# A change to a kernel

A Trainium2 kernel in Tile for eight cores. Each change is traced through the code before it is run; then its result is given, and at the end why.

## The inputs

From the reference program:

~~~python
kernel_name = 'mk_adj_resnorm_d2_adj_r2_051084'
~~~

The reference program's inputs, by name, type and shape, before any split over the cores:

~~~text
x: bfloat16 [128, 128, 512]
adj: bfloat16 [128, 128, 128]
L0_gnn_Wq: bfloat16 [512, 512]
L0_gnn_Wk: bfloat16 [512, 512]
L0_gnn_Wv: bfloat16 [512, 512]
L0_gnn_Wo: bfloat16 [512, 512]
L1_gnn_router_w: bfloat16 [512, 4]
L1_gnn_router_b: bfloat16 [4]
L1_gnn_expert_w: bfloat16 [4, 512, 512]
L1_gnn_bn_gamma: bfloat16 [4, 512]
L1_gnn_bn_beta: bfloat16 [4, 512]
~~~

## The kernel

This version passes the check below.

~~~python
from contextlib import nullcontext
from concourse import mybir
import concourse.bass as bass
from concourse.masks import make_identity
from concourse.libnrt import PhysicalAddress, logical_to_physical_core_id
from concourse.replica_groups import get_dma_mask_from_physical
F32 = mybir.dt.float32
BF = mybir.dt.bfloat16
I32 = mybir.dt.int32
ACT = mybir.ActivationFunctionType
OP = mybir.AluOpType
AX = mybir.AxisListType
NB = 16
G = 4
NH = 16
HD = 32
D = 512
N = 128
PIECES = (1,) * 16
SCALE = D ** -0.5
GROUPS = [list(range(8))]
def input_shard_spec():
    c = ("core_a", "core_b", "hbm")
    return {"x": (c, None, None), "adj": (c, None, None)}
def kernel(tc, ins, outs):
    nc = tc.nc
    x_d, adj_d, out_d = ins["x"], ins["adj"], outs[0]
    with tc.sbuf_pool(name="per", bufs=1) as per:
        x1 = [per.tile([128, D], BF, name=f"x1_{b}") for b in range(NB)]
        ob = [per.tile([128, D], BF, name=f"ob_{b}") for b in range(NB)]
        ident = per.tile([128, 128], BF, name="ident")
        make_identity(nc, ident[:])
        idx_i = per.tile([128, NB], I32, name="idx_i")
        stat_sb = per.tile([128, 37], F32, name="stat_sb")
        flag = per.tile([1, 1], I32, name="flag")
        gam = per.tile([128, 4, 4], BF, name="gam")
        bet = per.tile([128, 4, 4], BF, name="bet")
        gat = per.tile([128, 8, 37], F32, name="gat")
        eps = per.tile([128, 1], F32, name="eps")
        nc.gpsimd.memset(eps[:], 1e-5)
        nc.gpsimd.memset(stat_sb[:], 0.0)
        for safe in (False, True):
            if safe:
                rv = nc.values_load(flag[0:1, 0:1], min_val=0, max_val=1)
            with tc.If(rv != 0) if safe else nullcontext():
                phase1(tc, nc, ins, x1, ob, ident, idx_i, stat_sb, gam, bet, gat, safe)
                phase2(tc, nc, out_d, x1, ob, ident, idx_i, gam, bet, gat, eps, None if safe else flag)
def phase1(tc, nc, ins, x1, ob, ident, idx_i, stat_sb, gam, bet, gat, safe):
    x_d, adj_d = ins["x"], ins["adj"]
    with (
        tc.sbuf_pool(name="c1", bufs=1) as c1,
        tc.sbuf_pool(name="wk", bufs=2) as wk,
        tc.sbuf_pool(name="sm", bufs=4) as sm,
        tc.psum_pool(name="pw", bufs=7) as pw,
        tc.psum_pool(name="pst", bufs=1) as pst,
    ):
        xs = []
        adj = []
        wn = {}
        wT = {}
        for nm in ("Wq", "Wk", "Wv", "Wo"):
            wn[nm] = c1.tile([128, 4, D], BF, name=f"n{nm}")
            wT[nm] = c1.tile([128, 4, D], BF, name=f"t{nm}")
        ew = c1.tile([128, 4 * 4 * D], BF, name="ew")
        rw = c1.tile([128, 4, 4], BF, name="rw")
        rb = c1.tile([128, 4], BF, name="rb")
        io4 = c1.tile([128, G, 4], F32, name="io4")
        mhalf = c1.tile([128, 1], F32, name="mhalf")
        o128 = c1.tile([128, 1], BF, name="o128")
        ohall = c1.tile([128, NB, 4], BF, name="ohall")
        rbm = c1.tile([128, 4], BF, name="rbm")
        o1 = c1.tile([128, 128], BF, name="o1")
        vt = [c1.tile([128, NH, HD + 1], BF, name=f"v{i}") for i in range(4)]
        adj_all = c1.tile([128, NB, N], BF, name="adj_all")
        def load_x(g):
            t = c1.tile([128, G, D], BF, name=f"x_{g}")
            sl = slice(g * G, g * G + G)
            if g == 0:
                for i in range(G):
                    nc.sync.dma_start(out=t[:, i, :], in_=x_d[i])
            else:
                nc.sync.dma_start(out=t[:], in_=x_d[sl].rearrange("b n d -> n b d"))
            nc.sync.dma_start(out=adj_all[:, sl, :], in_=adj_d[sl].rearrange("b n m -> n b m"))
            for i in range(G):
                xs.append(t[:, i, :])
                adj.append(adj_all[:, g * G + i, :])
        def load_w(nm, eng):
            for c in range(4):
                eng.dma_start(out=wn[nm][:, c, :], in_=ins["L0_gnn_" + nm][c * 128:(c + 1) * 128, :])
        load_w("Wq", nc.scalar)
        load_x(0)
        load_w("Wk", nc.scalar)
        load_x(1)
        load_w("Wv", nc.scalar)
        load_w("Wo", nc.scalar)
        with nc.allow_non_contiguous_dma("small parameter loads"):
            nc.sync.dma_start(out=rw[:], in_=ins["L1_gnn_router_w"].rearrange("(c p) e -> p c e", p=128))
            nc.sync.dma_start(out=rb[:], in_=ins["L1_gnn_router_b"][:].partition_broadcast(128))
        load_x(2)
        load_x(3)
        for e in range(4):
            nc.sync.dma_start(out=ew[:, e * 2048:(e + 1) * 2048].rearrange("p (c k) -> p c k", c=4),
                              in_=ins["L1_gnn_expert_w"][e].rearrange("(c p) k -> p c k", p=128))
        with nc.allow_non_contiguous_dma("small parameter loads"):
            for e in range(4):
                nc.sync.dma_start(out=gam[:, e, :], in_=ins["L1_gnn_bn_gamma"][e].rearrange("(c p) -> p c", p=128))
                nc.sync.dma_start(out=bet[:, e, :], in_=ins["L1_gnn_bn_beta"][e].rearrange("(c p) -> p c", p=128))
        nc.gpsimd.memset(mhalf[:], -0.5)
        nc.gpsimd.memset(o128[:], 1.0 / 128)
        for v in vt:
            nc.gpsimd.memset(v[:, :, HD:HD + 1], 1.0)
        for g in range(G):
            for e in range(4):
                nc.gpsimd.memset(io4[:, g, e:e + 1], float(e - 4))
        nc.gpsimd.memset(o1[:], 1.0)
        nc.gpsimd.tensor_scalar(out=rbm[:], in0=rb[:], scalar1=1.0 / 128, scalar2=None, op0=OP.mult)
        def transpose_w(nm, oc):
            pt = pw.tile([128, 4, 128], BF, name="pt", tag="w")
            for ic in range(4):
                nc.tensor.transpose(pt[:, ic, :], wn[nm][:, oc, ic * 128:(ic + 1) * 128], ident[:])
            nc.vector.tensor_copy(wT[nm][:, :, oc * 128:(oc + 1) * 128], pt[:])
        st = pst.tile([128, 4, 2, 4], F32, name="st")
        aT = c1.tile([128, NB, N], BF, name="aT")
        rsall = c1.tile([128, NB, NH], F32, name="rsall")
        E = c1.tile([128, NB, N], BF, name="E")
        xaT, qT, kT, pt_, ot_, zT_ = {}, {}, {}, {}, {}, {}
        def xT(b):
            g, i = divmod(b, G)
            if i == 0:
                xaT[g] = wk.tile([128, 4, G * N], BF, name="xaT", bufs=3)
            pt = pw.tile([128, 4, N], BF, name="pt", tag="w")
            for c in range(4):
                nc.tensor.transpose(pt[:, c, :], xs[b][:, c * 128:(c + 1) * 128], ident[:])
            nc.vector.tensor_copy(xaT[g][:, :, i * N:(i + 1) * N], pt[:])
        def adjT(g):
            sl = slice(g * G, g * G + G)
            pt = pw.tile([128, G, N], BF, name="pt", tag="w")
            for i in range(G):
                nc.tensor.transpose(pt[:, i, :], adj[g * G + i], ident[:])
            nc.vector.tensor_copy(aT[:, sl, :], pt[:])
            nc.scalar.activation(E[:, sl, :], aT[:, sl, :], ACT.Exp, scale=2.0)
        def qk(g, c, which):
            dst, nm = ((qT, "Wq"), (kT, "Wk"))[which]
            if c == 0:
                dst[g] = wk.tile([128, 4, G * N], BF, name="qT" if which == 0 else "kT")
            pp = pw.tile([128, D], F32, name="pp", tag="w")
            for k in range(4):
                nc.tensor.matmul(pp[:], wT[nm][:, k, c * 128:(c + 1) * 128], xaT[g][:, k, :], start=(k == 0), stop=(k == 3))
            nc.scalar.copy(dst[g][:, c, :], pp[:])
        def vproj(b):
            g, i = divmod(b, G)
            v = vt[b % 4]
            pv = pw.tile([128, D], F32, name="pv", tag="w")
            for k in range(4):
                nc.tensor.matmul(pv[:], xaT[g][:, k, i * N:(i + 1) * N], wT["Wv"][:, k, :], start=(k == 0), stop=(k == 3))
            nc.scalar.copy(v[:, :, 0:HD], pv[:].rearrange("p (h d) -> p h d", h=NH))
        def scores(b):
            g, i = divmod(b, G)
            sl = slice(i * N, (i + 1) * N)
            s4 = [pw.tile([128, 4, N], F32, name=f"s{j}", tag="w") for j in range(4)]
            for c in range(4):
                for j in range(4):
                    pr = slice(32 * j, 32 * j + 32)
                    nc.tensor.matmul(s4[j][:, c, :], kT[g][pr, c, sl], qT[g][pr, c, sl], start=True, stop=True, skip_group_check=True)
            p = pt_[b] = wk.tile([128, NH, N], BF, name="p", bufs=3)
            for j in range(4):
                nc.scalar.activation(p[:, j * 4:j * 4 + 4, :], s4[j][:], ACT.Exp, scale=SCALE)
            for half in range(2):
                hs = slice(half * 8, half * 8 + 8)
                nc.vector.tensor_tensor(out=p[:, hs, :], in0=p[:, hs, :], in1=E[:, b, :].unsqueeze(1).to_broadcast([128, 8, N]), op=OP.mult)
        def pv(b):
            p, v = pt_[b], vt[b % 4]
            ot = ot_[b] = wk.tile([128, NH, HD], BF, name="ot")
            for hf in range(2):
                o = pw.tile([128, 8, HD + 1], F32, name="o", tag="w")
                for q in range(8):
                    h = hf * 8 + q
                    nc.tensor.matmul(o[:, q, :], p[:, (h % 4) * 4 + h // 4, :], v[:, h, :], start=True, stop=True, skip_group_check=True)
                rs = rsall[:, b, hf * 8:hf * 8 + 8].unsqueeze(2)
                nc.vector.reciprocal(rs, o[:, :, HD:HD + 1])
                nc.vector.tensor_tensor(out=ot[:, hf * 8:hf * 8 + 8, :], in0=o[:, :, 0:HD], in1=rs.to_broadcast([128, 8, HD]), op=OP.mult)
        def oTr(b):
            otf = ot_[b][:].rearrange("p h d -> p (h d)")
            po = pw.tile([128, 4, N], BF, name="po", tag="w")
            for c in range(4):
                nc.tensor.transpose(po[:, c, :], otf[:, c * 128:(c + 1) * 128], ident[:])
            oT = ot_[b] = wk.tile([128, 4, N], BF, name="oT")
            nc.vector.tensor_copy(oT[:], po[:])
        def wo_ln(b, act=False, pe_res=False):
            oT = ot_[b]
            pa = pw.tile([128, D], F32, name="pa", tag="w")
            if pe_res:
                nc.tensor.matmul(pa[:], ident[:], xs[b], start=True, stop=False)
            for c in range(4):
                nc.tensor.matmul(pa[:], oT[:, c, :], wT["Wo"][:, c, :], start=(c == 0 and not pe_res), stop=(c == 3))
            if pe_res:
                h_ = pa
            else:
                h_ = wk.tile([128, D], F32, name="h_")
                nc.vector.tensor_tensor(out=h_[:], in0=pa[:], in1=xs[b], op=OP.add)
            bs = sm.tile([128, 6], F32, name="bs")
            nc.vector.bn_stats(bs[:], h_[:])
            mv = sm.tile([128, 2], F32, name="mv")
            nc.vector.bn_aggr(mv[:], bs[:])
            ve = sm.tile([128, 1], F32, name="ve")
            nc.gpsimd.tensor_scalar(out=ve[:], in0=mv[:, 1:2], scalar1=1e-5, scalar2=None, op0=OP.add)
            rstd = sm.tile([128, 1], F32, name="rstd")
            nc.gpsimd.tensor_tensor(out=rstd[:], in0=ve[:], in1=mhalf[:], op=OP.pow)
            if act:
                nm = sm.tile([128, 1], F32, name="nm")
                nc.vector.tensor_scalar(out=nm[:], in0=mv[:, 0:1], scalar1=rstd[:], scalar2=-1.0, op0=OP.mult, op1=OP.mult)
                nc.scalar.activation(x1[b][:], h_[:], ACT.Identity, scale=rstd[:], bias=nm[:])
            else:
                nc.vector.tensor_scalar(out=x1[b][:], in0=h_[:], scalar1=mv[:, 0:1], scalar2=rstd[:], op0=OP.subtract, op1=OP.mult)
        def attn_safe(b):
            g, i = divmod(b, G)
            sl = slice(i * N, (i + 1) * N)
            v = vt[b % 4]
            ot = ot_[b] = wk.tile([128, NH, HD], BF, name="ot")
            a2 = wk.tile([128, N], F32, name="a2", bufs=1)
            nc.vector.tensor_scalar(out=a2[:], in0=adj[b], scalar1=2.0, scalar2=None, op0=OP.mult)
            for j in range(4):
                s4 = pw.tile([128, 4, N], F32, name="s4", tag="w")
                pr = slice(32 * j, 32 * j + 32)
                for c in range(4):
                    nc.tensor.matmul(s4[:, c, :], qT[g][pr, c, sl], kT[g][pr, c, sl], start=True, stop=True, skip_group_check=True)
                lg = wk.tile([128, 4, N], F32, name="lg", bufs=1)
                nc.vector.scalar_tensor_tensor(out=lg[:], in0=s4[:], scalar=SCALE, in1=a2[:].unsqueeze(1).to_broadcast([128, 4, N]),
                                               op0=OP.mult, op1=OP.add)
                mx = sm.tile([128, 4, 1], F32, name="mx_s")
                mn = sm.tile([128, 4, 1], F32, name="mn_s")
                nc.vector.tensor_reduce(out=mx[:], in_=lg[:], axis=AX.X, op=OP.max)
                nc.vector.tensor_reduce(out=mn[:], in_=lg[:], axis=AX.X, op=OP.min)
                nc.vector.tensor_tensor(out=lg[:], in0=lg[:], in1=mx[:].to_broadcast([128, 4, N]), op=OP.subtract)
                nc.vector.tensor_tensor(out=mx[:], in0=mx[:], in1=mn[:], op=OP.subtract)
                nz = sm.tile([128, 4, 1], F32, name="nz_s")
                nc.vector.tensor_scalar(out=nz[:], in0=mn[:], scalar1=0.0, scalar2=None, op0=OP.not_equal)
                nc.vector.tensor_scalar(out=mx[:], in0=mx[:], scalar1=0.0, scalar2=None, op0=OP.not_equal)
                nc.vector.tensor_tensor(out=nz[:], in0=nz[:], in1=mx[:], op=OP.max)
                pe_ = wk.tile([128, 4, N], BF, name="pe_", bufs=1)
                nc.scalar.activation(pe_[:], lg[:], ACT.Exp)
                sr = sm.tile([128, 4, 1], F32, name="sr_s")
                nc.vector.tensor_reduce(out=sr[:], in_=pe_[:], axis=AX.X, op=OP.add)
                nc.vector.reciprocal(sr[:], sr[:])
                nc.vector.tensor_tensor(out=sr[:], in0=sr[:], in1=nz[:], op=OP.mult)
                pT = pw.tile([128, 4, N], BF, name="pT", tag="w")
                for c in range(4):
                    nc.tensor.transpose(pT[:, c, :], pe_[:, c, :], ident[:])
                ps = wk.tile([128, 4, N], BF, name="ps", bufs=1)
                nc.vector.tensor_copy(ps[:], pT[:])
                o = pw.tile([128, 4, HD + 1], F32, name="o_s", tag="w")
                for c in range(4):
                    nc.tensor.matmul(o[:, c, :], ps[:, c, :], v[:, c * 4 + j, :], start=True, stop=True, skip_group_check=True)
                nc.vector.tensor_tensor(out=ot[:].rearrange("p (c j) d -> p j c d", j=4)[:, j], in0=o[:, :, 0:HD], in1=sr[:].to_broadcast([128, 4, HD]), op=OP.mult)
        def guard():
            bad = c1.tile([128, 2, NB * NH], F32, name="bad")
            rf = rsall[:].rearrange("p b h -> p (b h)")
            lo, hi = (1 - 1e-5) / 128, (1 + 1e-5) / 128
            nc.gpsimd.tensor_scalar(out=bad[:, 0, :], in0=rf, scalar1=2.0 ** -100, scalar2=2.0 ** 30, op0=OP.max, op1=OP.min)
            nc.gpsimd.tensor_scalar(out=bad[:, 1, :], in0=rf, scalar1=lo, scalar2=hi, op0=OP.max, op1=OP.min)
            nc.vector.tensor_tensor(out=bad[:, 0, :], in0=bad[:, 0, :], in1=rf, op=OP.not_equal)
            nc.vector.tensor_tensor(out=bad[:, 1, :], in0=bad[:, 1, :], in1=rf, op=OP.is_equal)
            b2 = sm.tile([128, 2], F32, name="b2")
            nc.vector.tensor_reduce(out=b2[:, 0:1], in_=bad[:], axis=AX.XY, op=OP.add)
            nc.vector.tensor_reduce(out=b2[:, 1:2], in_=amx[:], axis=AX.X, op=OP.max)
            nc.vector.tensor_scalar(out=b2[:, 1:2], in0=b2[:, 1:2], scalar1=13.5, scalar2=None, op0=OP.is_gt)
            nc.vector.tensor_tensor(out=b2[:, 0:1], in0=b2[:, 0:1], in1=b2[:, 1:2], op=OP.add)
            pf = pw.tile([1, 1], F32, name="pf", tag="w")
            nc.tensor.matmul(pf[:], b2[:, 0:1], o1f[:, 0:1], start=True, stop=True)
            nc.vector.tensor_copy(stat_sb[0:1, 36:37], pf[:])
        amx = c1.tile([128, NB // G], F32, name="amx")
        o1f = c1.tile([128, 128], F32, name="o1f")
        nc.gpsimd.memset(o1f[:], 1.0)
        def guard_E(g):
            nc.vector.tensor_reduce(out=amx[:, g:g + 1], in_=aT[:, g * G:g * G + G, :].rearrange("p b n -> p (b n)"),
                                    axis=AX.X, op=OP.max, apply_absolute_value=True)
        R = 2
        pr_, xh_ = {}, {}
        def rA(b0):
            pr = pr_[b0] = pw.tile([128, R, 8], F32, name="pr", tag="w")
            for i in range(R):
                for c in range(4):
                    nc.tensor.matmul(pr[:, i, c:c + 1], x1[b0 + i][:, c * 128:(c + 1) * 128], o128[:], start=True, stop=True, skip_group_check=True)
            pd = sm.tile([128, R, 4, 4], F32, name="pd")
            nc.vector.tensor_tensor(out=pd[:], in0=pr[:, :, 0:4].unsqueeze(2).to_broadcast([128, R, 4, 4]),
                                    in1=rw[:].rearrange("p c e -> p e c").unsqueeze(1).to_broadcast([128, R, 4, 4]), op=OP.mult)
            ps = xh_[b0] = sm.tile([128, R, 4], F32, name="ps")
            nc.vector.tensor_reduce(out=ps[:], in_=pd[:], axis=AX.X, op=OP.add)
        def rB(b0):
            pr = pr_[b0]
            nc.tensor.matmul(pr[:, :, 4:8], o1[:], rbm[:].unsqueeze(1).to_broadcast([128, R, 4]), start=True, stop=False, skip_group_check=True)
            nc.tensor.matmul(pr[:, :, 4:8], o1f[:], xh_[b0][:], start=False, stop=True, skip_group_check=True)
            sl = slice(b0, b0 + R)
            mx = sm.tile([128, R, 1], F32, name="mx")
            nc.vector.tensor_reduce(out=mx[:], in_=pr[:, :, 4:8], axis=AX.X, op=OP.max)
            eq = sm.tile([128, R, 4], F32, name="eq")
            nc.vector.tensor_tensor(out=eq[:], in0=pr[:, :, 4:8], in1=mx[:].to_broadcast([128, R, 4]), op=OP.is_ge)
            nc.vector.tensor_tensor(out=eq[:], in0=eq[:], in1=io4[:, 0:R, :], op=OP.mult)
            am = sm.tile([128, R, 1], F32, name="am")
            nc.vector.tensor_reduce(out=am[:], in_=eq[:], axis=AX.X, op=OP.min)
            nc.vector.tensor_scalar(out=idx_i[:, sl], in0=am[:].rearrange("p g o -> p (g o)"), scalar1=4.0, scalar2=3.0, op0=OP.add, op1=OP.min)
            nc.vector.tensor_tensor(out=ohall[:, sl, :], in0=io4[:, 0:R, :], in1=am[:].to_broadcast([128, R, 4]), op=OP.is_equal)
        def router(b0):
            rA(b0)
            rB(b0)
        def zt(b):
            pz = pw.tile([128, 4, N], F32, name="pz", tag="w")
            for c in range(4):
                nc.tensor.matmul(pz[:, c, :], x1[b][:, c * 128:(c + 1) * 128], aT[:, b, :], start=True, stop=True, skip_group_check=True)
            zT_[b] = wk.tile([128, 4, N], BF, name="zT", bufs=13)
            nc.scalar.copy(zT_[b][:], pz[:])
        def moe(b):
            ev = nc.tensor.value_load(idx_i[0:1, b:b + 1], min_val=0, max_val=3)
            pu = pw.tile([128, D], F32, name="pu", tag="w")
            for c in range(4):
                nc.tensor.matmul(pu[:], zT_[b][:, c, :], ew[:, bass.ds(ev * 2048 + c * 512, 512)], start=(c == 0), stop=(c == 3))
            sq = sq_[b] = wk.tile([128, D], BF, name="sq", bufs=7)
            if b < NB - 3:
                nc.scalar.copy(ob[b][:], pu[:])
                nc.scalar.activation(sq[:], ob[b][:], ACT.Square)
            else:
                nc.vector.tensor_copy(ob[b][:], pu[:])
                nc.scalar.activation(sq[:], pu[:], ACT.Square)
        sq_ = {}
        zero = c1.tile([128, 32], BF, name="zero")
        nc.gpsimd.memset(zero[:], 0.0)
        def stats(b):
            if b == 0:
                nc.tensor.matmul(st[:].rearrange("p c t e -> p (c t e)"), ident[:], zero[:], start=True, stop=False, skip_group_check=True)
            for q, src in enumerate((ob[b], sq_[b])):
                for c in range(4):
                    nc.tensor.matmul(st[:, c, q, :], src[:, c * 128:(c + 1) * 128], ohall[:, b, :], start=False, stop=(b == NB - 1),
                                     skip_group_check=True)
        def finish():
            nc.vector.tensor_reduce(out=stat_sb[:, 32:36], in_=ohall[:].rearrange("p b e -> p e b"), axis=AX.X, op=OP.add)
            nc.vector.tensor_copy(stat_sb[:, 0:32].rearrange("p (c t e) -> p c t e", c=4, t=2), st[:])
        def safe_order():
            for nm in ("Wq", "Wk", "Wv", "Wo"):
                for c in range(4):
                    transpose_w(nm, c)
            for g in range(NB // G):
                adjT(g)
                for i in range(G):
                    xT(g * G + i)
                for c in range(4):
                    qk(g, c, 0)
                    qk(g, c, 1)
                for b in range(g * G, g * G + G):
                    vproj(b)
                    attn_safe(b)
                    oTr(b)
                    wo_ln(b)
                    if b % R == R - 1:
                        router(b - R + 1)
                        for a in range(b - R + 1, b + 1):
                            zt(a)
                            moe(a)
                            stats(a)
        def warm(n):
            wz = c1.tile([128, D], BF, name="wz")
            nc.vector.memset(wz[:], 0.0)
            pd = pw.tile([128, D], F32, name="pd", tag="w")
            for _ in range(n):
                nc.tensor.matmul(pd[:], wz[:, 0:128], wz[:], start=True, stop=True, skip_group_check=True)
        def on(f, b, *a):
            if 0 <= b < NB:
                f(b, *a)
        def fast_order():
            warm(8)
            for c in range(4):
                xT(c)
                transpose_w("Wq", c)
            for c in range(4):
                qk(0, c, 0)
                transpose_w("Wk", c)
            for c in range(4):
                qk(0, c, 1)
                transpose_w("Wv", c)
            adjT(0)
            vproj(0)
            for c in range(4):
                transpose_w("Wo", c)
            for b in range(G, 2 * G):
                xT(b)
            LZ, LM = 3, 12
            for t in range(NB - 1):
                g, i = divmod(t, G)
                scores(t)
                if t < NB - G:
                    qk(g + 1, i, 0)
                else:
                    moe(t - LM)
                on(wo_ln, t - 2, t - 2 >= 10)
                on(pv, t - 1)
                on(vproj, t + 1)
                on(xT, t + 2 * G)
                if t < NB - G:
                    qk(g + 1, i, 1)
                if t >= LZ and (t - LZ) % R == R - 1:
                    router(t - LZ - R + 1)
                on(oTr, t - 1)
                if i == 2 and g < 3:
                    adjT(g + 1)
                on(zt, t - LZ)
                on(stats, t - LM - 1)
                if i == 3:
                    guard_E(g)
            scores(15)
            moe(3)
            wo_ln(13, True)
            stats(2)
            pv(14)
            moe(4)
            stats(3)
            oTr(14)
            pv(15)
            zt(12)
            moe(5)
            stats(4)
            guard_E(3)
            wo_ln(14, True, True)
            oTr(15)
            rA(12)
            zt(13)
            moe(6)
            stats(5)
            wo_ln(15, True, True)
            rB(12)
            for b in range(7, 9):
                moe(b)
                stats(b - 1)
            zt(14)
            guard()
            for b in range(9, 11):
                moe(b)
                stats(b - 1)
            rA(14)
            zt(15)
            moe(11)
            stats(10)
            rB(14)
            for b in range(12, 16):
                moe(b)
                stats(b - 1)
            stats(15)
        (safe_order if safe else fast_order)()
        with tc.collective(replica_groups=GROUPS, shared_outs=[gat[:]], sems=1, alternate_barrier_sems=safe) as cc:
            finish()
            inc = cc.remote_dma_broadcast_einops(gat[:], stat_sb[:], remote_sem=cc.sems[0], repeat="R p f -> S p R f")
            cc.wait_inc(cc.sems[0], inc, acquire=[gat[:]])
def phase2(tc, nc, out_d, x1, ob, ident, idx_i, gam, bet, gat, eps, flag):
    with (
        tc.sbuf_pool(name="c2", bufs=1) as c2,
        tc.sbuf_pool(name="land", bufs=1) as lp,
        tc.sbuf_pool(name="w2", bufs=3) as w2,
        tc.psum_pool(name="p2", bufs=1) as p2,
    ):
        land = [lp.tile([128, 7, w, D], BF, name=f"land{j}") for j, w in enumerate(PIECES)]
        evs = [None if b < 2 else nc.vector.value_load(idx_i[0:1, b:b + 1], min_val=0, max_val=3) for b in range(NB)]
        sums = c2.tile([128, 37], F32, name="sums")
        nc.vector.tensor_reduce(out=sums[:], in_=gat[:].rearrange("p r f -> p f r"), axis=AX.X, op=OP.add)
        rc = c2.tile([128, 4], F32, name="rc")
        nc.vector.tensor_scalar(out=rc[:], in0=sums[:, 32:36], scalar1=float(N), scalar2=1.0, op0=OP.mult, op1=OP.max)
        nc.vector.reciprocal(rc[:], rc[:])
        m_ = c2.tile([128, 4, 2, 4], F32, name="m_")
        nc.vector.tensor_tensor(out=m_[:].rearrange("p c t e -> p (c t) e"), in0=sums[:, 0:32].rearrange("p (q e) -> p q e", e=4), in1=rc[:].unsqueeze(1).to_broadcast([128, 8, 4]), op=OP.mult)
        var = c2.tile([128, 4, 4], F32, name="var")
        nc.vector.tensor_tensor(out=var[:], in0=m_[:, :, 0], in1=m_[:, :, 0], op=OP.mult)
        nc.vector.tensor_tensor(out=var[:], in0=m_[:, :, 1], in1=var[:], op=OP.subtract)
        sd = c2.tile([128, 4, 4], F32, name="sd")
        nc.scalar.activation(sd[:], var[:], ACT.Sqrt, bias=eps[:])
        nc.vector.reciprocal(sd[:], sd[:])
        A = c2.tile([128, 4, 4], BF, name="A")
        Bt = c2.tile([128, 4, 4], F32, name="Bt")
        Bb = c2.tile([128, 4, 4], BF, name="Bb")
        nc.vector.tensor_tensor(out=A[:], in0=sd[:], in1=gam[:].rearrange("p e c -> p c e"), op=OP.mult)
        nc.vector.tensor_tensor(out=Bt[:], in0=m_[:, :, 0], in1=A[:], op=OP.mult)
        nc.vector.tensor_tensor(out=Bb[:], in0=bet[:].rearrange("p e c -> p c e"), in1=Bt[:], op=OP.subtract)
        first = []
        for b in range(2):
            ev = nc.tensor.value_load(idx_i[0:1, b:b + 1], min_val=0, max_val=3)
            for src in (A, Bb):
                pt = p2.tile([128, D], F32, name="pt", tag="t", bufs=8)
                for c in range(4):
                    nc.tensor.matmul(pt[:, c * 128:(c + 1) * 128], src[:, c, bass.ds(ev, 1)].to_broadcast([128, 128]), ident[:],
                                     start=True, stop=True, skip_group_check=True)
                first.append(pt)
        if flag is not None:
            nc.vector.tensor_scalar(out=flag[:], in0=sums[0:1, 36:37], scalar1=0.0, scalar2=None, op0=OP.not_equal)
        res = [w2.tile([128, w, D], BF, name=f"res{j}", bufs=1) for j, w in enumerate(PIECES)]
        slot = [(j, i) for j, w in enumerate(PIECES) for i in range(w)]
        def finish_batch(b):
            t = w2.tile([128, D], BF, name="t") if b >= 2 else w2.tile([128, D], BF, name="t0", bufs=1)
            nc.vector.tensor_tensor(out=t[:], in0=ob[b][:], in1=tabs[0][:, bass.ds(evs[b] * D, D)] if b >= 2 else first[2 * b][:], op=OP.mult)
            nc.vector.tensor_tensor(out=t[:], in0=t[:], in1=tabs[1][:, bass.ds(evs[b] * D, D)] if b >= 2 else first[2 * b + 1][:], op=OP.add)
            r = w2.tile([128, D], BF, name="r")
            if b < 2:
                nc.vector.scalar_tensor_tensor(out=r[:], in0=t[:], scalar=0.0, in1=x1[b][:], op0=OP.max, op1=OP.add)
            else:
                y = w2.tile([128, D], BF, name="y")
                nc.scalar.activation(y[:], t[:], ACT.Relu)
                nc.vector.tensor_tensor(out=r[:], in0=y[:], in1=x1[b][:], op=OP.add)
            bs = w2.tile([128, 6], F32, name="bs")
            nc.vector.bn_stats(bs[:], r[:])
            mv = w2.tile([128, 2], F32, name="mv")
            nc.vector.bn_aggr(mv[:], bs[:])
            s2 = w2.tile([128, 1], F32, name="s2")
            nc.scalar.activation(s2[:], mv[:, 1:2], ACT.Sqrt, bias=eps[:])
            nc.vector.reciprocal(s2[:], s2[:])
            j, i = slot[b]
            nc.vector.tensor_scalar(out=res[j][:, i, :], in0=r[:], scalar1=mv[:, 0:1], scalar2=s2[:], op0=OP.subtract, op1=OP.mult)
        tabs = []
        finish_batch(0)
        for q, src in enumerate((A, Bb)):
            tab = c2.tile([128, 4 * D], BF, name=f"tab{q}")
            for e in range(4):
                pt = p2.tile([128, D], F32, name="pt", tag="t", bufs=8)
                for c in range(4):
                    nc.tensor.matmul(pt[:, c * 128:(c + 1) * 128], src[:, c, e:e + 1].to_broadcast([128, 128]), ident[:],
                                     start=True, stop=True, skip_group_check=True)
                nc.scalar.copy(tab[:, e * D:(e + 1) * D], pt[:])
            tabs.append(tab)
        for b in range(1, NB):
            finish_batch(b)
        n_p = len(PIECES)
        with tc.collective(replica_groups=GROUPS, shared_outs=[l[:] for l in land], sems=n_p) as cc:
            for arm in tc.SwitchCoreId([mybir.EngineType.Pool, mybir.EngineType.SP], n=256):
                rank = arm.logical % 8
                base = arm.logical - rank
                if rank == 0:
                    cc.wait_entry_barrier(synchronizes=[l[:] for l in land])
                    b0 = 0
                    for j, w in enumerate(PIECES):
                        tot = 0
                        for r_ in range(1, 8):
                            sp = logical_to_physical_core_id(base + r_, arm.node_id_4)
                            tot += bin(get_dma_mask_from_physical(sp, arm.pa.phys)).count("1")
                        cc.wait_inc(cc.sems[j], tot, acquire=[land[j][:]])
                        nc.sync.dma_start(out=out_d[b0:b0 + w].rearrange("b n d -> n b d"), in_=res[j][:])
                        assert w == 1
                        nc.sync.dma_start(out=out_d[:].rearrange("(r b) n d -> n r b d", b=NB)[:, 1:8, b0, :], in_=land[j][:, :, 0, :])
                        b0 += w
                else:
                    t_ = PhysicalAddress.from_phys(logical_to_physical_core_id(base, arm.node_id_4), arm.node_id_4)
                    mask = get_dma_mask_from_physical(arm.pa.phys, t_.phys)
                    for j in range(n_p):
                        cc.remote_dma(land[j][:, rank - 1], res[j][:], remote_sem=cc.sems[j], pid=t_.pnc,
                                      routing_id=t_.rid, dma_engine_mask=mask)
~~~

## The check

Each version is built for the chip and then run in the instruction-level simulator with its race detector on. The run must end, and the outputs must be finite and agree with the reference within bounds. A version can fail by a data race, a semaphore race, a deadlock, NaN or inf, wrong values, a read of memory that it has not written, or a refusal by the build. The simulator fills memory that was never written with NaN and refuses most reads of bytes that still belong to an earlier tile. Tile gives a tile its slot at its first write; tiles of one tag take their slots in the order in which the code first writes them, while other ready work may be reordered; a deadlock over slots is found when the kernel is built.

## Change 1, to the kernel above

~~~diff
--- before.py
+++ after.py
@@ -389,35 +389,37 @@
                 if t < NB - G:
                     qk(g + 1, i, 0)
                 else:
-                    moe(t - LM)
+                    zt(t - LZ)
+                    on(stats, t - LM - 1)
                 on(wo_ln, t - 2, t - 2 >= 10)
                 on(pv, t - 1)
                 on(vproj, t + 1)
                 on(xT, t + 2 * G)
                 if t < NB - G:
                     qk(g + 1, i, 1)
+                else:
+                    moe(t - LM)
                 if t >= LZ and (t - LZ) % R == R - 1:
                     router(t - LZ - R + 1)
-                on(oTr, t - 1)
                 if i == 2 and g < 3:
                     adjT(g + 1)
-                on(zt, t - LZ)
-                on(stats, t - LM - 1)
+                if t < NB - G:
+                    on(zt, t - LZ)
+                on(oTr, t - 1)
                 if i == 3:
                     guard_E(g)
             scores(15)
+            zt(12)
+            stats(2)
+            wo_ln(13, True)
+            pv(14)
             moe(3)
-            wo_ln(13, True)
-            stats(2)
-            pv(14)
             moe(4)
             stats(3)
             oTr(14)
             pv(15)
-            zt(12)
             moe(5)
             stats(4)
-            guard_E(3)
             wo_ln(14, True, True)
             oTr(15)
             rA(12)
~~~

### Trace

1. Hunks in order.
 - Loop, else branch: for t >= 12, `moe(t - LM)` moves later and `zt(t - LZ)` plus `on(stats, t - LM - 1)` take its place (tag "w" PSUM slots, `zT` ring of 13, `sq` ring of 7, bank `st`).
 - Loop, later: `on(oTr, t - 1)` goes after `adjT` and `zt`. `on(zt, t - LZ)` remains only for t < 12. The trailing `on(stats, ...)` disappears.
 - Tail: `zt(12)`, `stats(2)`, `wo_ln(13, True)`, `pv(14)` now precede `moe(3)`. The later `zt(12)` is removed.
 - Tail: `guard_E(3)` is removed (`amx` column 3, read of `aT`).

2. Does the early `zt` read an `x1` with no writer yet? `zt(t - 3)` reads `x1[t-3]`, which `wo_ln(t - 2)` writes one trip before. At t=12, `zt(9)` needs `wo_ln(9)`, traced at t=11. At t=14, `zt(11)` needs `wo_ln(11)`, traced at t=13. In the tail `zt(12)` needs `wo_ln(12)`, traced at t=14. For `aT`, batches 12 to 15 come from `adjT(3)` at t=10 (`i == 2 and g < 3`, g=2). Every read has a writer.

3. Is any `stats` lost or early? For t < 12, t - 13 is negative, so `on` skipped it anyway. At t=12 the argument is -1. At t=13 `stats(0)` follows `moe(0)` from t=12; at t=14 `stats(1)` follows `moe(1)`. The tail's `stats(2)` follows `moe(2)` from t=14. `stats(3)`, `stats(4)` and the rest keep their places after `moe(3)`, `moe(4)`. The opening matmul with `start=True` remains in `stats(0)`, and the others use `start=False`, so by the PSUM page of the Trainium skill nothing clears the bits of bank `st` again in that group. The sum is intact.

4. Can the rings lock? `zT` has 13 slots: `zt(12)` is the thirteenth first write, so it needs no release. `zt(13)` needs slot 0, whose last reader `moe(0)` was traced at t=12. `sq` has 7: at most two are live across `moe`/`stats` pairs. `ot` and `oT` have 2: `pv(14)` reuses the slot of `ot` 12, read by `oTr(12)` at t=13; `oTr(14)` reuses the slot of `oT` 12, read by `wo_ln(12)` at t=14. `p` has 3: `scores(15)` reuses that of batch 12, read by `pv(12)` at t=13.

5. Tag "w" has 7 slots. The new order takes one slot each in `zt`, `wo_ln`, `moe`, `oTr`, and two in `pv`; each is filled and evacuated within its own function. `router` holds `pr` from `rA` to `rB` with nothing between in the loop, and the tail's `rA(12)`..`rB(12)` span is unaltered: `zt(13)`, `moe(6)`, `wo_ln(15, True, True)`, three tiles. No cycle appears.

6. Does `oTr(t - 1)` still follow `pv(t - 1)` and precede `wo_ln(t - 1)`? `pv` is earlier in the same trip, and `wo_ln` comes next trip; for 13, `oTr(13)` is at t=14 and `wo_ln(13)` in the tail. It holds.

7. Who writes `amx[:, 3:4]` now? The only writer is `guard_E(g)`: `out=amx[:, g:g + 1]`. In the loop it runs at `i == 3`, with t in `range(NB - 1)`, that is 0..14. The trips with i=3 are t=3, 7, 11, giving g=0, 1, 2. Trip t=15 does not exist, so g=3 came from the removed tail call alone. `amx = c1.tile([128, NB // G], F32, name="amx")` has four columns and no memset (the memset next to it is for `o1f`).

8. Is column 3 read? `guard()` stays in the tail and issues `nc.vector.tensor_reduce(out=b2[:, 1:2], in_=amx[:], axis=AX.X, op=OP.max)`, which covers all four columns on 128 partitions. The fourth value per partition was never written. The simulator holds NaN there. It might be absorbed by the max or by the `is_gt` against 13.5, so whether it would reach `stat_sb[0:1, 36:37]` is not shown; the Trainium skill does not say. The read itself occurs on every schedule, since no write exists to be ordered before it.

9. Could the safe branch supply it? `safe_order` calls neither `guard_E` nor `guard`, and it is a separate trace with its own `c1`, later. It does not.

10. Weighing: the reordered work closes on slots, values and `st`. The removed `guard_E(3)` leaves `amx[:, 3:4]` unwritten before the full-width reduce in `guard()`, which is certain. The forecast is a read of memory never written; a NaN report from that same read is the next likeliest form.

Verdict before the run: it reads memory that it has not written, or goes out of bounds (chance of passing: 5 in 100).

### Result

The version read memory that it had not written, or went out of bounds.

~~~text
concourse.bass_interp.WorkerFailure: Worker process crashed during simulation: 1 (exit code 1), 2 (exit code 1), 3 (exit code 1), 4 (exit code 1), 5 (exit code 1), 6 (exit code 1), 7 (exit code 1), 8 (exit code 1)
Worker 1 raised RuntimeError: Attempt to read data for sbuf tensor amx_253 (id: 75) accessed memory that's partially uninitialized
(The other workers' errors are in this exception's `raised`, and on stderr.)
~~~

## Trying a fix

Steps 7 and 8 of the trace found this fault. The partially uninitialized `amx_253` in the message is `amx`: columns 0 to 2 have their `guard_E` calls, column 3 has none, and `guard()` reduces all four. The name and the word "partially" match only that read.

~~~diff
--- before.py
+++ after.py
@@ -421,4 +421,5 @@
             moe(5)
             stats(4)
+            guard_E(3)
             wo_ln(14, True, True)
             oTr(15)
~~~

The restored `guard_E(3)` writes column 3 of `amx` from `aT` batches 12 to 15, which `adjT(3)` filled at t=10, and it stands before `guard()`. It takes no slot, since `amx` and `aT` already exist with one buffer each. The remaining risk is that the early stop hid a second fault in the moved `zt`, `stats` or `oTr` calls; steps 2 to 6 of the trace find their writers and slots in order, so that weighs little. Chance of passing: 92 in 100.

The patched version passed the check.

The run confirms that column 3 of `amx` was the fault and that no second one lay behind it in the check; the patched version was not run on a chip. The patch cures the fault: the maximum again covers all sixteen batches. It gives up only the deletion of `guard_E(3)`; the reordering stays. Directly after `scores(15)` would also do, since `aT` is filled by then.

## Why change 1 failed

The rule comes from the check's text: a version can fail by a read that covers bytes never written. Before the change the tail's own `guard_E(3)` protected the full-width maximum in `guard()`, because `range(NB - 1)` ends the loop before a fourth trip with `i == 3`.

On a chip the column would hold whatever bytes were left there, and group 3's adjacency would go unchecked by the 13.5 threshold. The flag, which each core takes from the sum over all eight cores, could then send all eight to the safe branch needlessly, or miss an input that needs it. This is not run; the code shows the guard is broken, not what the leftover bytes are.

The trace in hindsight. The forecast was right, and by the real cause: steps 7 and 8 decided it. The result closes the doubt in step 8 about whether NaN would travel further: the run stops at the read. The patched version passed with all the moved calls in place, which agrees with steps 2 to 6 on their writers and slots.

Step 5 lists the calls in the tail's `rA(12)`..`rB(12)` span that take a "w" slot. The span also holds `stats(5)`, which takes none, so the count of three tiles is right. Its slot counts are right for the functions it names, but `scores`, with four slots, is left out of the list.

To carry over. When a reordering deletes a call, list the slices that call alone writes and run the loop's condition to its last trip to see whether another call fills them before any read that covers them.
